# A change to a kernel

A Trainium2 kernel in raw Bass. Each change is traced through the code before it is run; then its result is given, and at the end why.

## The inputs

The reference program's inputs, by name, type and shape:

~~~text
x: float32 [3125, 256]
src: int32 [50000]
dst: int32 [50000]
edge_weight: float32 [50000]
L0_gnn_weight1: float32 [64, 256]
L0_gnn_weight2: float32 [64, 256]
L0_gnn_gamma: float32 [256]
L0_gnn_beta: float32 [256]
L0_ffn_W_gat: float32 [256, 16]
L0_ffn_att_src: float32 [4, 4]
L0_ffn_att_dst: float32 [4, 4]
L0_ffn_b_gat: float32 [16]
L0_ffn_ln_gamma: float32 [16]
L0_ffn_ln_beta: float32 [16]
L0_ffn_W1: float32 [4, 256, 512]
L0_ffn_b1: float32 [4, 512]
L0_ffn_W2: float32 [4, 512, 256]
L0_ffn_b2: float32 [4, 256]
L0_ffn_edge_index: int32 [2, 32768]
L1_gnn_W_qkv: float32 [256, 768]
L1_gnn_b_qkv: float32 [768]
L1_gnn_W_out: float32 [256, 256]
L1_gnn_b_out: float32 [256]
L1_ffn_gate_w: float32 [256, 16]
L1_ffn_gate_b: float32 [16]
L1_ffn_w1: float32 [16, 256, 512]
L1_ffn_b1: float32 [16, 512]
L1_ffn_w2: float32 [16, 512, 256]
L1_ffn_b2: float32 [16, 256]
L1_ffn_gamma: float32 [256]
L1_ffn_beta: float32 [256]
~~~

## The kernel

This version passes the check below. Parts that the changes do not touch are left out, as marked.

~~~python
from contextlib import ExitStack
import concourse.bass as bass
from concourse import mybir
F32 = mybir.dt.float32
BF16 = mybir.dt.bfloat16
I32 = mybir.dt.int32
ALU = mybir.AluOpType
ACT = mybir.ActivationFunctionType
AX = mybir.AxisListType.X
P = 128
N = 3125
D = 256
# ... lines 13 to 31 left out
GI = 16
# ... lines 33 to 78 left out
def kernel_body(nc, x, src, dst, edge_weight, g0_w1, g0_w2, g0_gamma, g0_beta, f0_wgat,
# ... lines 80 to 107 left out
    def hold(eng, sem, value):
        if isinstance(value, int):
            eng.wait_ge(sem, value)
        else:
            name = str(eng.engine)
            if name not in ticks:
                ticks[name] = top.enter_context(nc.semaphore("tick_" + name.split(".")[-1]))
            eng.wait_ge(sem, value)
            eng.sem_inc(ticks[name], 1)
    with top:
# ... lines 118 to 1020 left out
        def gnn0_dense(H, gam, bet):
            ctx, sb, ps, sem = phase()
            with ctx:
# ... lines 1024 to 1038 left out
                with nc.Block() as block:
# ... lines 1040 to 1081 left out
                    def _(pe):
                        def sums(g):
                            hold(pe, added, g + 1)
                            for s in range(GT):
                                if not zero(g) or s >= 2:
                                    hold(pe, columns, g * GT + max(s - 1, 0))
                                nc.tensor.transpose(psT[:, s % 2, 0:P], nx[:, s, 0:P], ident[:, :])
                                nc.tensor.transpose(psT[:, s % 2, P:D], nx[:, s, P:D], ident[:, :]).then_inc(turned, 1)
                        loop(pe, NG, sums)
# ... lines 1091 to 1853 left out
                    @block.vector
                    def _(dve):
                        c = Count(dve, chain)
                        dve.wait_ge(rows_in, 16)
                        lay_gates(dve, 0)
                        for g in range(NG):
                            add_biases(dve, g)
                            if g + 1 < NG:
                                lay_gates(dve, g + 1)
                            dve.wait_ge(got[g], 16 * 2 * GT)
                            tiles = range(g * GT, (g + 1) * GT)
                            for n in range(2):
                                for t in tiles:
                                    c.inc(v.scalar_tensor_tensor(Y[:, t, :], chosen_y[:, n, t, :], weight[:, n, t:t + 1], Y[:, t, :], ALU.mult, ALU.add))
                                c.wait()
                            for t in tiles:
                                c.inc(v.bn_stats(st[:, t, :], Y[:, t, :]))
                            c.wait()
                            for t in tiles:
                                c.inc(v.bn_aggr(mv[:, t, :], st[:, t, :]))
                        c.wait()
                        dve.sem_inc(stats, 1)
                        dve.wait_ge(p_in, 16)
                        dve.wait_ge(rooted, 1)
                        c.seq(v.reciprocal(rs[:, :], sd[:, :]))
                        for g in range(NG):
                            tiles = slice(g * GT, (g + 1) * GT)
                            for t in range(g * GT, (g + 1) * GT):
                                c.inc(v.tensor_scalar(Y[:, t, :], Y[:, t, :], mv[:, t, 0:1], rs[:, t:t + 1], ALU.subtract, ALU.mult))
                            c.wait()
                            c.seq(v.tensor_tensor(Y[:, tiles, :], Y[:, tiles, :], gam[:, :].unsqueeze(1).broadcast_to([P, GT, D]), ALU.mult))
                            c.seq(v.tensor_tensor(X[:, tiles, :], X[:, tiles, :], Y[:, tiles, :], ALU.add))
                            dve.sem_inc(summed, 1)
        def attention_phase(nbrU, dlN, tile_u, Qs, acc):
            H, DH = 8, 32
            C1 = DH + 1
            SCALE = DH ** -0.5
            QU = 4
            HP, RING, LAG = GI // QU, 2 * GI // QU, 5
            TRIPS = NGU // 2
            AW = H * C1
            ctx, sb, ps, sem = phase()
            with ctx:
                KV = sb("KV", [P, 2, GI, 2 * D])
                hot, hotT = sb("hot", [P, RING * QU, P]), sb("hotT", [P, 2, QU * P])
                away = sb("away", [P, QU, P])
                S, ex = sb("S", [P, 2, GI, H]), sb("ex", [P, 2, GI, H])
                pen, gate = sb("pen", [P, 2, PW]), sb("gate", [1, 2, 2, H, GI + 1])
                F, R, M, A, E = (sb(n, [P, P]) for n in ("F", "R", "M", "A", "E"))
                low, high = sb("low", [1, H, GI + 1]), sb("high", [1, H, GI + 1])
                Cf, Cb, turned, colS = sb("Cf", [1, H, GI + 1]), sb("Cb", [1, H, GI + 1]), sb("turned", [1, 2, GI, H]), sb("colS", [P, 2])
                fac, diag, star, facS = sb("fac", [H, 1]), sb("diag", [H, H]), sb("star", [H, 2, P]), sb("facS", [P, H])
                msg = sb("msg", [P, 2, QU, H, C1])
                iS = sb("iS", [P, 2, GI], I32)
                den = sb("den", [P, NT * H])
                psQ, psT, psO, psM = ps("psQ", [P, 2, QU * D]), ps("psT", [P, 512]), ps("psO", [P, 2, 512]), ps("psM", [P, 512])
                kv_in, pen_in = [sem(f"kv_in{k}") for k in range(RING)], [sem(f"pen_in{k}") for k in range(2)]
                staged, chain, squared, hots, quads, evac, expanded, q_read, scored = (
                    sem(n) for n in ("staged", "chain", "squared", "hots", "quads", "evac", "expanded", "q_read", "scored"))
                rows_s, ends, rowed, carried, cols_s, args, fac_out, exps, backs, exd = (
                    sem(n) for n in ("rows_s", "ends", "rowed", "carried", "cols_s", "args", "fac_out", "exps", "backs", "exd"))
                weighed, dens, outs, added, rescaled = (sem(n) for n in ("weighed", "dens", "outs", "added", "rescaled"))
                starred = sem("starred")
                def began(b, off):
                    return not isinstance(b, int) or RING * b + off >= 0
                def later(n, least):
                    return not isinstance(n, int) or n >= least
                with nc.Block() as block:
                    @block.gpsimd
                    def _(pool):
                        def body(b):
                            for s in range(2):
                                if not zero(b):
                                    hold(pool, weighed, RING * (b - 1) + HP * s + 1)
                                nc.gpsimd.tensor_copy(iS[:, s, :], nbrU[:, bass.ds((2 * b + s) * GI, GI)]).then_inc(staged, 1)
                                hold(pool, staged, 2 * b + s + 1)
                                for j in range(HP):
                                    k = HP * s + j
                                    if j and not zero(b):
                                        hold(pool, weighed, RING * (b - 1) + k + 1)
# ... lines 1934 to 1939 stand in the diff
                        def body(b):
                            for s in range(2):
                                g = 2 * b + s
                                if not zero(b):
                                    hold(sp, args, g - 1)
                                    hold(sp, starred, 2 * (g - 2) + 1)
                                sp.dma_start(pen[:, s, :], pen_tab[bass.ds(g, 1), :, :].rearrange("a p w -> p (a w)")).then_inc(pen_in[s], 16)
                                sp.dma_start(gate[:, s, :, :, :].rearrange("p n h i -> p (n h i)"), gate_tab[bass.ds(g, 1), :]).then_inc(pen_in[s], 16)
                        loop(sp, TRIPS, body)
                    @block.vector
                    def _(dve):
                        c = Count(dve, chain)
                        flat = lambda t: t.rearrange("p h i -> p (h i)")
                        c.inc(v.memset(high[:, :, GI:GI + 1], -BIG))
                        c.inc(v.memset(Cf[:, :, :], -BIG))
                        c.inc(v.memset(acc[:, :, :], 0.0))
                        c.wait()
                        def products(b, k):
                            s, u, q = k // HP, k % HP * QU, RING * b + k
                            hold(dve, kv_in[k], 16 * QU * (b + 1))
                            hold(dve, expanded, q + 1)
                            v.tensor_tensor(KV[:, s, u:u + QU, 0:D], KV[:, s, u:u + QU, 0:D], psQ[:, k % 2, :].rearrange("p (x d) -> p x d", d=D),
                                            ALU.mult).then_inc(q_read, 1)
                        def scores(b, k):
                            s, u, q = k // HP, k % HP * QU, RING * b + k
                            hold(dve, q_read, q + 1)
                            v.tensor_reduce(S[:, s, u:u + QU, :], KV[:, s, u:u + QU, 0:D].rearrange("p x (h c) -> p x h c", c=DH), AX, ALU.add).then_inc(scored, 1)
                        def unit_ends(b, k):
                            g, o = 2 * b + k // HP, 1 - k // HP
                            hold(dve, pen_in[o], 32 * (b if o else b + 1))
                            hold(dve, rows_s, g)
                            v.tensor_tensor_scan(F[:, :], pen[:, o, 0:P], psM[:, 0:P], -BIG, ALU.add, ALU.max).then_inc(ends, 1)
                            v.tensor_tensor_scan(R[:, ::-1], pen[:, o, 1:P + 1][:, ::-1], psM[:, 0:P][:, ::-1], -BIG, ALU.add, ALU.max).then_inc(ends, 1)
                        def across(b, k):
                            g, o = 2 * b + k // HP, 1 - k // HP
                            row_of = lambda j: psM[0:1, j * P:(j + 1) * P].rearrange("p (i h) -> p h i", h=H)
                            c.inc(v.tensor_copy(low[:, :, 0:1], Cf[:, :, GI:GI + 1]))
                            hold(dve, rowed, g)
                            c.inc(v.tensor_copy(low[:, :, 1:GI + 1], row_of(1)))
                            c.inc(v.tensor_copy(high[:, :, 0:GI], row_of(2)))
                            hold(dve, chain, c.base + c.n)
                            c.inc(v.tensor_tensor_scan(flat(Cf[:, :, :]), flat(gate[:, o, 0, :, :]), flat(low[:, :, :]), -BIG, ALU.add, ALU.max))
                            c.inc(v.tensor_tensor_scan(flat(Cb[:, :, :])[:, ::-1], flat(gate[:, o, 1, :, :])[:, ::-1], flat(high[:, :, :])[:, ::-1], -BIG, ALU.add, ALU.max))
                            hold(dve, chain, c.base + c.n)
                            v.tensor_copy(turned[:, 0, :, :].rearrange("p i h -> p h i"), Cf[:, :, 0:GI]).then_inc(carried, 1)
                            v.tensor_copy(turned[:, 1, :, :].rearrange("p i h -> p h i"), Cb[:, :, 1:GI + 1]).then_inc(carried, 1)
                        def maxima(b, k):
                            g, o = 2 * b + k // HP, 1 - k // HP
                            hold(dve, cols_s, g)
                            c.inc(v.tensor_copy(colS[:, :], psM[:, 3 * P:3 * P + 2]))
                            hold(dve, chain, c.base + c.n)
                            c.inc(v.tensor_tensor_scan(F[:, :], pen[:, o, 0:P], psM[:, 0:P], colS[:, 0:1], ALU.add, ALU.max))
                            c.inc(v.tensor_tensor_scan(R[:, ::-1], pen[:, o, 1:P + 1][:, ::-1], psM[:, 0:P][:, ::-1], colS[:, 1:2], ALU.add, ALU.max))
                            hold(dve, chain, c.base + c.n)
                            c.inc(v.tensor_tensor(M[:, :], F[:, :], R[:, :], ALU.max))
                            hold(dve, chain, c.base + c.n)
                            c.inc(v.tensor_scalar(fac[:, :], colS[0:H, 0:1], M[0:H, 0:1], 0.0, ALU.subtract, ALU.min))
                            c.inc(v.tensor_tensor(A[:, :], psM[:, 0:P], M[:, :], ALU.subtract))
                            hold(dve, chain, c.base + c.n)
                            dve.sem_inc(args, 1)
                        def tiles_of(b, k):
                            q = RING * b + k - LAG - 1
                            return [dve.value_load(tile_u[0:1, bass.ds(QU * q + 2 * x, 1)], min_val=0, max_val=NT - 1) for x in range(2)]
                        def add(b, k, x, t):
                            n = 2 * (RING * b + k - LAG - 1) + x
                            hold(dve, outs, n + 1)
                            if later(n, 1):
                                hold(dve, added, n)
                            if x == 0 and (k - LAG - 1) % HP == 0:
                                g = 2 * b + (k - LAG - 1) // HP
                                if not later(g, 1):
                                    dve.sem_inc(rescaled, 1)
                                else:
                                    hold(dve, exd, g + 1)
                                    tile = acc[:, bass.ds(t, 1), :].rearrange("p a (h c) -> p (a h) c", h=H)
                                    v.tensor_tensor(tile, tile, facS[:, :].unsqueeze(2).broadcast_to([P, H, C1]), ALU.mult).then_inc(rescaled, 1)
                                    hold(dve, rescaled, g + 1)
                            v.tensor_tensor(row(acc, t), row(acc, t), psO[:, x, 0:AW], ALU.add).then_inc(added, 1)
                        def weigh(b, k):
                            slot = (k - LAG) % RING
                            s, u = slot // HP, slot % HP * QU
                            hold(dve, exd, 2 * b + (k - LAG) // HP + 1)
                            v.tensor_tensor(msg[:, k % 2, :, :, 0:DH], KV[:, s, u:u + QU, D:2 * D].rearrange("p x (h c) -> p x h c", c=DH),
                                            ex[:, s, u:u + QU, :].unsqueeze(3).broadcast_to([P, QU, H, DH]), ALU.mult).then_inc(weighed, 1)
# ... lines 2024 to 2032 stand in the diff
                                unit_ends(b, k)
                            if past and j == 1:
                                maxima(b, k)
                            if summing:
                                add(b, k, 0, t[0])
                            if new:
                                scores(b, k)
                            if past and j == 0:
# ... lines 2041 to 2047 stand in the diff
                            for k in range(RING):
                                step(b, k)
                            if c.n < PER:
                                dve.sem_inc(chain, PER - c.n)
                                c.n = PER
                        loop(dve, TRIPS, body)
                        c.end(TRIPS)
                        for k in range(LAG + 1):
                            step(TRIPS, k, False)
                        dve.wait_ge(added, NU // 2)
                        heads = acc[:, :, :].rearrange("p t (h c) -> p (t h) c", c=C1)
                        c.seq(v.tensor_scalar(den[:, :], heads[:, :, DH], 1e-30, None, ALU.max))
                        c.seq(v.reciprocal(den[:, :], den[:, :]))
                        c.seq(v.tensor_tensor(heads[:, :, 0:DH], heads[:, :, 0:DH], den[:, :].unsqueeze(2).broadcast_to([P, NT * H, DH]), ALU.mult))
                    @block.tensor
                    def _(pe):
                        def turn_hots(b, k):
                            n, at = RING * b + k + 2, (k + 2) % RING * QU
                            hold(pe, hots, n + 1)
                            if later(n, 1):
                                hold(pe, evac, n)
                            for x in range(QU):
                                ins = nc.tensor.transpose(psT[:, x * P:(x + 1) * P], hot[:, at + x, :], ident[:, :])
                            ins.then_inc(quads, 1)
                        def expand(b, k):
                            q = RING * b + k + 1
                            hold(pe, evac, q + 1)
                            if later(q, 2):
                                hold(pe, q_read, q - 1)
                            for x in range(QU):
                                if x % 2 == 0:
                                    t = pe.value_load(tile_u[0:1, bass.ds(QU * q + x, 1)], min_val=0, max_val=NT - 1)
                                ins = nc.tensor.matmul(psQ[:, (k + 1) % 2, x * D:(x + 1) * D], hotT[:, (k + 1) % 2, x * P:(x + 1) * P],
                                                       Qs[:, bass.ds(t, 1), :].rearrange("p a d -> p (a d)"), start=True, stop=True)
                            ins.then_inc(expanded, 1)
                        def out(b, k):
                            q, slot = RING * b + k - LAG, (k - LAG) % RING
                            hold(pe, weighed, q + 1)
                            hold(pe, dens, q + 1)
                            for x in range(QU):
                                if x % 2 == 0 and later(q, 1):
                                    hold(pe, added, 2 * (q - 1) + x // 2 + 1)
                                ins = nc.tensor.matmul(psO[:, x // 2, 0:AW], hot[:, QU * slot + x, :], msg[:, k % 2, x, :, :].rearrange("p h c -> p (h c)"),
                                                       start=(x % 2 == 0), stop=(x % 2 == 1))
                                if x % 2:
                                    ins.then_inc(outs, 1)
# ... lines 2094 to 2099 stand in the diff
                                    hold(pe, exd, g - 1)
                                nc.tensor.transpose(psM[:, 0:P], S[:, o, :, :].rearrange("p i h -> p (i h)"), ident[:, :]).then_inc(rows_s, 1)
                            if new:
                                expand(b, k)
                            if past and j == 0:
                                hold(pe, ends, 2 * g)
                                nc.tensor.matmul(psM[0:1, P:2 * P], F[:, P - 1:P], ident[:, :], start=True, stop=True)
                                nc.tensor.matmul(psM[0:1, 2 * P:3 * P], R[:, 0:1], ident[:, :], start=True, stop=True).then_inc(rowed, 1)
                            if new:
                                turn_hots(b, k)
                            if past and j == 0:
                                hold(pe, carried, 2 * g)
                                for n in range(2):
                                    ins = nc.tensor.matmul(psM[:, 3 * P + n:3 * P + n + 1], turned[0:1, n, :, :].rearrange("p i h -> p (i h)"), ones[0:1, 0:1],
                                                           start=True, stop=True)
                                ins.then_inc(cols_s, 1)
                            if past and j == 1:
                                hold(pe, exps, g)
# ... lines 2118 to 2124 stand in the diff
                        turn_hots(0, -1)
                        def body(b):
                            for k in range(RING):
                                step(b, k)
                        loop(pe, TRIPS, body)
                        for k in range(LAG):
                            step(TRIPS, k, False)
                    @block.scalar
                    def _(act):
                        def one_hots(b, k):
                            n, at = RING * b + k + 2, (k + 2) % RING * QU
                            if later(n, RING):
                                hold(act, outs, 2 * (n - RING) + 2)
                            for x in range(QU):
                                a.activation(away[:, x, :], iota_free[:, :], ACT.Square, bias=dlN[:, bass.ds(QU * n + x, 1)]).then_inc(squared, 1)
                            hold(act, squared, QU * (n + 1))
                            a.activation(hot[:, at:at + QU, :], away[:, :, :], ACT.Relu, bias=ones[:, 0:1], scale=-1.0).then_inc(hots, 1)
                        def lay_hots(b, k):
                            n = RING * b + k + 2
                            hold(act, quads, n + 1)
                            if later(n, 2):
                                hold(act, expanded, n - 1)
                            a.copy(hotT[:, k % 2, :], psT[:, :]).then_inc(evac, 1)
                        def cut_node(b, k):
                            o = 1 - k // HP
                            hold(act, pen_in[o], 32 * (b if o else b + 1))
                            a.activation(star[:, 1, :], iota_free[0:H, :], ACT.Square, bias=pen[0:H, o, PW - 1:PW]).then_inc(starred, 1)
                            hold(act, starred, 2 * (2 * b + k // HP) - 1)
                            a.activation(star[:, 0, :], star[:, 1, :], ACT.Relu, bias=ones[0:H, 0:1], scale=-1.0).then_inc(starred, 1)
                            hold(act, starred, 2 * (2 * b + k // HP))
                            a.activation(star[:, 1, :], star[:, 0, :], ACT.Identity, bias=ones[0:H, 0:1], scale=-1.0)
                        def exponents(b, k):
                            g = 2 * b + k // HP
                            hold(act, args, g)
                            a.activation(E[:, :], A[:, :], ACT.Exp, scale=SCALE)
                            a.activation(fac[:, :], fac[:, :], ACT.Exp, scale=SCALE).then_inc(fac_out, 1)
                            hold(act, fac_out, g)
                            a.mul(diag[:, :], ident[0:H, 0:H], fac[:, 0:1]).then_inc(exps, 1)
                        def lay_exponents(b, k):
                            g, o = 2 * b + k // HP, 1 - k // HP
                            hold(act, backs, g)
                            if later(g, 2):
                                hold(act, rescaled, g - 1)
                            if later(g, 3):
                                hold(act, weighed, HP * (g - 2))
                            a.copy(facS[:, :], psM[:, 3 * P + 4:3 * P + 4 + H])
                            a.copy(ex[:, o, :, :].rearrange("p i h -> p (i h)"), psM[:, P:2 * P]).then_inc(exd, 1)
                        def sums(b, k):
                            q, slot = RING * b + k - LAG, (k - LAG) % RING
                            s, u = slot // HP, slot % HP * QU
                            hold(act, exd, 2 * b + (k - LAG) // HP + 1)
                            if later(q, 2):
                                hold(act, outs, 2 * (q - 1))
# ... lines 2178 to 2183 stand in the diff
                                cut_node(b, k)
                            if past and j == 1:
                                exponents(b, k)
                            if new:
# ... lines 2188 to 2194 stand in the diff
                            lay_hots(0, k)
                        def body(b):
                            for k in range(RING):
                                step(b, k)
                        loop(act, TRIPS, body)
                        for k in range(LAG):
                            step(TRIPS, k, False)
        def out_phase(agg):
            H, DH = 8, 32
            ctx, sb, ps, sem = phase()
            with ctx:
                XNR = sb("XNR", [P, NT, D])
                wo, bo = sb("wo", [P, 2, D]), sb("bo", [P, D])
                u, ut = sb("u", [P, GT, D]), sb("ut", [P, 2, GT, P])
                psT, psO = ps("psT", [P, 2, 512]), ps("psO", [P, 2, 512])
                w_in, summed, turned, columns, done, added, chain = (sem(n) for n in ("w_in", "summed", "turned", "columns", "done", "added", "chain"))
                with nc.Block() as block:
                    @block.sync
                    def _(sp):
                        sp.dma_start(wo[:, :, :], g1_wout.rearrange("(k p) n -> p k n", p=P)).then_inc(w_in, 16)
                        sp.dma_start(bo[:, :], g1_bout.partition_broadcast(P)).then_inc(w_in, 16)
                        sp.dma_start(XNR[:, :, :], table_rows(xn_tab)).then_inc(w_in, 16)
                    @block.vector
                    def _(dve):
                        dve.wait_ge(w_in, 48)
                        def body(g):
                            if not zero(g):
                                hold(dve, turned, g * GT)
                            for s in range(GT):
                                t = g * GT + s
                                v.tensor_tensor(u[:, s, :].rearrange("p (c h) -> p c h", h=H), row(agg, t).rearrange("p (h c) -> p c h", h=H)[:, 0:DH, :],
                                                row(XNR, t).rearrange("p (c h) -> p c h", h=H), ALU.add).then_inc(summed, 1)
                            for s in range(GT):
                                t = g * GT + s
                                v.tensor_tensor(row(X, t), row(X, t), bo[:, :], ALU.add).then_inc(chain, 1)
                            for s in range(GT):
                                t = g * GT + s
                                hold(dve, done, t + 1)
                                hold(dve, chain, t + 1)
                                v.tensor_tensor(row(X, t), row(X, t), psO[:, s % 2, 0:D], ALU.add).then_inc(added, 1)
                        loop(dve, NG, body)
                    @block.tensor
                    def _(pe):
                        pe.wait_ge(w_in, 48)
                        def body(g):
                            for s in range(GT):
                                hold(pe, summed, g * GT + s + 1)
                                if not zero(g) or s >= 2:
                                    hold(pe, columns, g * GT + max(s - 1, 0))
                                nc.tensor.transpose(psT[:, s % 2, 0:P], u[:, s, 0:P], ident[:, :])
                                nc.tensor.transpose(psT[:, s % 2, P:D], u[:, s, P:D], ident[:, :]).then_inc(turned, 1)
                            for s in range(GT):
                                hold(pe, columns, g * GT + s + 1)
                                if not zero(g) or s >= 2:
                                    hold(pe, added, g * GT + max(s - 1, 0))
                                for k in range(2):
                                    ins = nc.tensor.matmul(psO[:, s % 2, 0:D], ut[:, k, s, :], wo[:, k, :], start=(k == 0), stop=(k == 1))
                                ins.then_inc(done, 1)
                        loop(pe, NG, body)
                    @block.scalar
                    def _(act):
                        def body(g):
                            for s in range(GT):
                                hold(act, turned, g * GT + s + 1)
                                if not zero(g):
                                    hold(act, done, g * GT)
                                a.copy(ut[:, :, s, :], psT[:, s % 2, 0:D].rearrange("p (k c) -> p k c", k=2)).then_inc(columns, 1)
                        loop(act, NG, body)
        start_phase()
        i_ctx = ExitStack()
        with i_ctx:
            nbrU = keep_sb(i_ctx, "nbrU", [P, NU], I32)
            dlN = keep_sb(i_ctx, "dlN", [P, NU + UP])
            tile_u = keep_sb(i_ctx, "tile_u", [P, NU + UP], I32)
            g_ctx = ExitStack()
            with g_ctx:
                srcI, dlI, wI = (keep_sb(g_ctx, n, [P, NI]) for n in ("srcI", "dlI", "wI"))
                tile_row = keep_sb(g_ctx, "tile_row", [P, NI], I32)
                zeros = keep_sb(g_ctx, "zeros", [P, SUM_ROWS // P // ZP * D])
                H0 = [keep_sb(g_ctx, "H1", [P, 2, D]), keep_sb(g_ctx, "H2", [P, 2, D])]
# ... lines 2275 to 2356 left out
~~~

## The check

Each version is built for the chip and then run in the instruction-level simulator with its race detector on. The run must end, and the outputs must be finite and agree with the reference within bounds. A version can fail by a data race, a semaphore race, a deadlock, NaN or inf, wrong values, a read of memory that it has not written, or a refusal by the build. The simulator fills memory that was never written with NaN and refuses most reads of bytes that still belong to an earlier tile.

## Change 1, to the kernel above

~~~diff
--- before.py
+++ after.py
@@ -1934,6 +1934,7 @@
                                     for u in range(QU * j, QU * j + QU):
                                         pool.indirect_dma_start(out=KV[:, s, u, :], out_offset=None, in_=kv_tab,
                                                                 in_offset=bass.IndirectOffsetOnAxis(ap=iS[:, s, u:u + 1], axis=0)).then_inc(kv_in[k], 16)
+                                    hold(pool, kv_in[k], 16 * QU * (b + 1))
                         loop(pool, TRIPS, body)
                     @block.sync
                     def _(sp):
@@ -2024,9 +2025,11 @@
                         PER = 2 * (5 + 6)
                         def step(b, k, new=True):
                             j, past = k % HP, began(b, k - HP) and (new or k < HP)
-                            summing = began(b, k - LAG - 1)
+                            summing, weighing = began(b, k - LAG - 1), began(b, k - LAG) and (new or k < LAG)
                             if summing:
                                 t = tiles_of(b, k)
+                            if weighing and j != 1:
+                                weigh(b, k)
                             if new:
                                 products(b, k)
                             if past and j == 0:
@@ -2041,7 +2044,7 @@
                                 across(b, k)
                             if summing:
                                 add(b, k, 1, t[1])
-                            if began(b, k - LAG) and (new or k < LAG):
+                            if weighing and j == 1:
                                 weigh(b, k)
                         def body(b):
                             c.at(b, PER)
@@ -2094,6 +2097,8 @@
                         def step(b, k, new=True):
                             j, past = k % HP, began(b, k - HP) and (new or k < HP)
                             g, o = 2 * b + k // HP, 1 - k // HP
+                            if began(b, k - LAG) and j != 1:
+                                out(b, k)
                             if past and j == 0:
                                 hold(pe, scored, RING * b + k)
                                 if later(g, 2):
@@ -2118,7 +2123,7 @@
                                 nc.tensor.matmul(psM[:, 3 * P + 4:3 * P + 4 + H], star[:, 1, :], ident[0:H, 0:H], start=True, stop=False)
                                 nc.tensor.matmul(psM[:, 3 * P + 4:3 * P + 4 + H], star[:, 0, :], diag[:, :], start=False, stop=True)
                                 nc.tensor.transpose(psM[:, P:2 * P], E[:, :], ident[:, :]).then_inc(backs, 1)
-                            if began(b, k - LAG):
+                            if began(b, k - LAG) and j == 1:
                                 out(b, k)
                         turn_hots(0, -2)
                         expand(0, -1)
@@ -2178,6 +2183,8 @@
                             a.copy(msg[:, k % 2, :, :, DH], ex[:, s, u:u + QU, :]).then_inc(dens, 1)
                         def step(b, k, new=True):
                             j, past = k % HP, began(b, k - HP) and (new or k < HP)
+                            if began(b, k - LAG) and j != 1:
+                                sums(b, k)
                             if new:
                                 one_hots(b, k)
                             if past and j == 0:
@@ -2188,7 +2195,7 @@
                                 lay_hots(b, k)
                             if past and j == 1:
                                 lay_exponents(b, k)
-                            if began(b, k - LAG):
+                            if began(b, k - LAG) and j == 1:
                                 sums(b, k)
                         for k in range(-2, 0):
                             one_hots(0, k)
~~~

### Trace

1. The hunks, in order.
   - Pool gathers: adds `hold(pool, kv_in[k], 16 * QU * (b + 1))` after each quad's four gathers. Touches `kv_in[k]`.
   - DVE step, top: `weighing` is named, and `weigh` moves to the head of the step when `j != 1`. Touches `msg`, `KV`, `ex`, `weighed`, `exd`.
   - DVE step, tail: `weigh` stays at the end only for `j == 1`.
   - PE step, top: `out` moves to the head when `j != 1`. Touches `psO`, `hot`, `msg`, and semaphores `weighed`, `dens`, `added`, `outs`.
   - PE step, tail: `out` stays at the end for `j == 1`.
   - ACT step, top and tail: `sums` is split the same way. Touches `msg[..., DH]`, `dens`, `exd`, `outs`.

2. Constants: QU = 4, HP = 4, RING = 8, LAG = 5. At step (b, k), `products` handles quad 8b+k, `weigh`, `sums` and `out` handle q = 8b+k-5, and `add` handles 8b+k-6 = q-1. The unit stages run when `j` is 0 or 1, so they run at k = 0, 1, 4 and 5.

3. Pool hold. Can it starve? Each quad issues four gathers of 16, so trip b brings `kv_in[k]` to 64(b+1), exactly the awaited value. The gathers complete without needing a later Pool instruction. The Trainium skill's DMA page says the full increment means the data has landed, so the wait is met. `products` waits for the same value. The hold only slows Pool.

4. `weigh` at the head: does it overwrite `msg[:, k % 2]` while `out` reads it? That slot was last used by q-2. Formerly `add(b, k, ...)` for q-1 preceded it. Now the last add before it is the previous step's, for q-2, whose second half holds `outs` at n+1 = 2(q-2)+2 = 2(q-1). Those matmuls of q-2 are therefore finished, and the slot is free.

5. `weigh` inputs. At k = 6, b = 0 the hold is `exd` >= 0 + (1)//4 + 1 = 1. `lay_exponents` at ACT step (0, 5) supplies it, one step earlier. At k = 2, b = 1 the hold is 2 + (-3)//4 + 1 = 2, supplied at ACT step (1, 1). Leaving `j == 1` at the tail keeps the wait for a new unit behind `maxima`, which makes that unit's `args`. The columns D:2D of `KV` were gathered with the quad that `products` waited for five steps before, and `products` writes only 0:D. These accesses hold.

6. `sums` at the head writes `msg[:, k % 2, :, :, DH]`. For q >= 2 it holds `outs` >= 2(q-1), which covers q-2. Does ACT now block something PE needs? At (1, 0), q = 3, the hold is 4, met by `out(2)` at PE step (0, 7). ACT can pass.

7. `out` at the head, first trips. At (0, 5), `j == 1`, `out(0)` is still at the tail, with no `added` wait on its first half since q = 0. At (0, 6), q = 1, `out(1)` now opens the PE step.
   - First half: `hold(pe, added, 2 * (q - 1) + x // 2 + 1)` asks for `added` >= 1; the second half asks for 2.
   - DVE step (0, 6) does `weigh(1)`, then `products`, which needs `expanded` >= 7. PE step (0, 5) made quad 6 with `expand`, q = 8b+k+1.
   - `add` n = 0 needs `outs` >= 1, already given by `out(0)`. `added` becomes 1, then 2 after `scores`.

   So this step proceeds. At (0, 7), q = 2, the same pattern ends with `added` = 4.

8. Now the first step with `j == 0` in which `out` runs. At (0, 4), k - LAG = -1, so `began` is false and `out` is absent. PE there issues the transpose giving `rows_s` = 1. The next `j == 0` is (1, 0), where q = 3 and g = 2·1 + 0 = 2.
   - PE opens with `out(3)`. After `weighed` >= 4 and `dens` >= 4, x = 0 holds `added` >= 2·2 + 0 + 1 = 5.
   - `added` stands at 4 after DVE step (0, 7), where n was 2 and 3.
   - The increment from 4 to 5 comes from `add(1, 0, 0, t[0])`, with n = 2(8+0-6) = 4.

9. Can DVE reach that add? DVE step (1, 0) runs `weigh(3)`, which raises `weighed` to 4, then `products`, satisfied by `expand` of quad 8 in PE step (0, 7). Next comes `if past and j == 0: unit_ends(b, k)`; `began(1, -4)` holds since 8 - 4 >= 0. Inside it, `hold(dve, rows_s, g)` asks for `rows_s` >= 2. `add` of x = 0 is placed after `unit_ends`, so DVE stands at that hold.

10. Who raises `rows_s` to 2? Its one printed increment is PE's `nc.tensor.transpose(psM[:, 0:P], S[:, o, ...]).then_inc(rows_s, 1)`, once per `j == 0` step. The (1, 0) instance is now behind `out(3)` on PE. PE's queue cannot pass its own `added` hold: the Trainium skill's tensor-engine page gives only LDWEIGHTS a pull-ahead, with MATMULs in program order, and the blocking wait stands before the transpose in the same stream.
    The ring is closed: PE waits for `added` 5, which DVE makes after `rows_s` 2, which PE makes after `added` 5. Before the change the transpose, `expand`, the row matmuls, `turn_hots` and the column matmuls all preceded `out`, so DVE could get through.

11. Could another source of `added` or `rows_s` break the ring? `added` is raised in this phase only in `add`, on DVE, in sequence. ACT and Pool raise neither. Nor does timing matter, since every wait concerned is for an exact count that has a single producer.
    The second half of `out` would ask for `added` 6, from the add after `across`, which itself needs `rowed` from the blocked PE step; the ring would hold there as well.

12. Other modes. No new shape or operand appears, and no allocation grows. The reordered accesses checked in steps 4 to 6 are ordered up to the stall. No unordered access was found in trip 0. The stall does not depend on the schedule and is met on reaching trip 1, k = 0, in the attention phase. The forecast is a deadlock between PE and DVE.

Verdict before the run: it deadlocks (chance of passing: 3 in 100).

### Result

The version deadlocked.

~~~text
DeadlockException: Deadlock detected!
simulate(): machine quiescent with 5 timeline(s) still parked — deadlock:
  Core 0: DVE waits for PE, PE waits for DVE.
  The program has branches, so an instruction said to be still to come may never run.
  Core 0: DVE is stuck at I-9645 (EventSemaphore, just before kernel.py:1972): rows_s_20 (Sem121) is 1 and must be >= 2. PE I-11010 (Matmult, kernel.py:2106) would add 1, but comes 10 instructions after I-10993, where PE is stuck; 2 more instructions would add to it.
  Core 0: PE is stuck at I-10993 (EventSemaphore, just before kernel.py:2093): added_20 (Sem139) is 4 and must be >= 5. DVE I-9656 (TensorTensor, kernel.py:2018) would add 1, but comes 7 instructions after I-9645, where DVE is stuck; 27 more instructions would add to it.
  Core 0: ACT is stuck at I-11911 (EventSemaphore, just before kernel.py:2152): quads_20 (Sem116) is 10 and must be >= 11. PE I-11080 (Matmult, kernel.py:2073) would add 1, but comes 38 instructions after I-10993, where PE is stuck; 7 more instructions would add to it.
  Core 0: SP is stuck at I-9411 (EventSemaphore, just after kernel.py:1948): args_20 (Sem131) is 1 and must be >= 2. DVE I-9761 (EventSemaphore, just after kernel.py:1998) would add 1, but comes 54 instructions after I-9645, where DVE is stuck; 2 more instructions would add to it.
  Core 0: PL is stuck at I-9293 (EventSemaphore, just before kernel.py:1928): weighed_20 (Sem136) is 4 and must be >= 5. DVE I-9628 (TensorTensor, kernel.py:2023) adds 1 on each pass of its loop, and DVE is stuck in that loop at I-9645; 12 more instructions would add to it.
~~~

## Trying a fix

Steps 8 to 10 found this: PE stands at `added` 4 of 5, DVE at `rows_s` 1 of 2, both from `out(3)` leading PE step (1, 0). A repair must place `out` behind the row and column matmuls at `j == 0`; moving only its first half would not do.

~~~diff
--- before.py
+++ after.py
@@ -2098,5 +2098,5 @@
                             j, past = k % HP, began(b, k - HP) and (new or k < HP)
                             g, o = 2 * b + k // HP, 1 - k // HP
-                            if began(b, k - LAG) and j != 1:
+                            if began(b, k - LAG) and j > 1:
                                 out(b, k)
                             if past and j == 0:
@@ -2124,5 +2124,5 @@
                                 nc.tensor.matmul(psM[:, 3 * P + 4:3 * P + 4 + H], star[:, 0, :], diag[:, :], start=False, stop=True)
                                 nc.tensor.transpose(psM[:, P:2 * P], E[:, :], ident[:, :]).then_inc(backs, 1)
-                            if began(b, k - LAG) and j == 1:
+                            if began(b, k - LAG) and j <= 1:
                                 out(b, k)
                         turn_hots(0, -2)
~~~

At `j == 0` PE now supplies `rows_s`, `rowed` and `cols_s` before `out` waits for `added`, so both adds can run. At j of 2 or 3 no unit stage stands between DVE and its adds, so the early `out` is fed. The early `weigh` and `sums` still wait only on earlier steps. Each quad keeps one `out` and its counts. The main risk is an access race that the stall hid from trip 1 on; none was found. Chance of passing: 91 in 100.

The patched version passed the check.

The pass bears out that the ring is gone, and the race detector found no race behind it; the patched version was not run on a chip. The patch cures the fault. It gives up the early `out` at `j == 0`, and keeps it at 2 and 3.

"must place `out` behind the row and column matmuls" is false: `across` waits for `rowed`, not `cols_s`. Moving both DVE adds before `unit_ends` there might also do (not run).

## Why change 1 failed

The deciding rule comes from the code: two in-order streams each wait for an increment that stands behind the other's wait. The passing kernel kept `out` at the end of the step, after the transpose, the row matmuls and the column matmuls, so no increment that DVE needed to reach that step's adds was held back by it.

A chip would hang too (not run); the Trainium skill's page on debugging hangs names unsatisfiable semaphore waits as a cause.

The trace in hindsight. Steps 8 to 10 decided it, and they hold.

Step 6 is false in "met by `out(2)` at PE step (0, 7)": each `out` raises `outs` by 2, so 4 comes from `out(1)` at (0, 6), and `out(2)` brings it to 6. Its conclusion that ACT can pass stands: ACT is parked later, in `lay_hots`, on `quads`.

The pass bears out step 3: the new `kv_in[k]` hold does not starve Pool, and in the failing run Pool was parked on `weighed` instead. Step 11's second ring, through `rowed`, was not reached; the patched version removes it as well, since `out` follows the row matmuls there.

To carry over. When a wait-bearing block moves to the head of a step on one engine, list the increments it now delays there, and check whether the engine that must satisfy its wait reaches that point only after one of them; try the first step where the block and the delayed increment coincide.
